# A change to a kernel

A Trainium2 kernel in raw Bass. Each change is traced through the code before it is run; then its result is given, and at the end why.

## The inputs

From the reference program:

~~~python
kernel_name = 'mk_gnn_ffn_d2_gnn_r8_2bf898'
~~~

The reference program's inputs, by name, type and shape:

~~~text
x: float32 [6250, 256]
src: int32 [106250]
dst: int32 [106250]
edge_attr_3: float32 [106250, 3]
L0_gnn_W: float32 [256, 256]
L0_gnn_a_src: float32 [8, 32]
L0_gnn_a_dst: float32 [8, 32]
L0_gnn_edge_W: float32 [256, 3]
L0_gnn_edge_b: float32 [256]
L0_gnn_bias: float32 [256]
L0_ffn_W_fx: float32 [256, 512]
L0_ffn_b_fx: float32 [512]
L0_ffn_W_x: float32 [256, 512]
L0_ffn_b_x: float32 [512]
L0_ffn_W_slice: float32 [64, 64]
L0_ffn_b_slice: float32 [64]
L0_ffn_W_q: float32 [64, 64]
L0_ffn_W_k: float32 [64, 64]
L0_ffn_W_v: float32 [64, 64]
L0_ffn_W_out: float32 [512, 256]
L0_ffn_b_out: float32 [256]
L0_ffn_temperature: float32 [1, 8, 1, 1]
L1_gnn_W_u: float32 [8, 256]
L1_gnn_b_u: float32 [8]
L1_gnn_W_v: float32 [8, 256]
L1_ffn_Wr: float32 [256, 8]
L1_ffn_br: float32 [8]
L1_ffn_ln_g: float32 [8, 256]
L1_ffn_ln_b: float32 [8, 256]
L1_ffn_W1: float32 [8, 256, 1024]
L1_ffn_b1: float32 [8, 1024]
L1_ffn_W2: float32 [8, 1024, 256]
L1_ffn_b2: float32 [8, 256]
~~~

## The kernel

This version passes the check below. Parts that the changes do not touch are left out, as marked.

~~~python
import numpy as np
import concourse.bass as bass
from concourse import mybir
from contextlib import ExitStack
F32 = mybir.dt.float32
BF16 = mybir.dt.bfloat16
I32 = mybir.dt.int32
ALU = mybir.AluOpType
ACT = mybir.ActivationFunctionType
AX = mybir.AxisListType.X
N = 6250
E = 106250
D = 256
H = 8
HD = D // H
P = 125
NT = N // P
EP = E // P
Q = 128
QT = -(-N // Q)
NPAD = QT * Q
QL = N - (QT - 1) * Q
C = 4
# ... lines 24 to 32 left out
LN_EPS = 1e-5
G = 64
FH = 8
X = 8
# ... lines 37 to 44 left out
    def link(self, ins, wait=True):
        ins.then_inc(self.sem, 1)
        self.n += 1
        if wait:
            self.wait()
# ... lines 50 to 57 left out
def over(ap, axis, n):
    a = ap.unsqueeze(axis)
    shape = list(a.shape)
    shape[axis] = n
    return a.broadcast_to(shape)
def peeled(eng, n, body):
    body(0, True)
    with eng.Fori(1, n) as u:
        body(u, False)
# ... lines 67 to 74 left out
    def sb(self, name, shape, dt=F32):
        return self.stack.enter_context(self.nc.sbuf_tensor(name, shape, dt))
    def ps(self, name, shape, dt=F32):
        return self.stack.enter_context(self.nc.psum_tensor(name, shape, dt))
# ... lines 79 to 85 left out
        self.a, self.b, self.rstd, self.nbias = (m.sb(name + s, [p, nt]) for s in ("_na", "_nb", "_rstd", "_nbias"))
    def tile(self, v, t, x):
        return v.bn_stats(self.st[:, bass.ds(t, 1), :].rearrange("p a c -> p (a c)"), x.rearrange("p a c -> p (a c)"))
    def statistics(self, eng, v, x):
        n = self.unroll
        with eng.Fori(0, self.nt // n) as u:
            for r in range(n):
                self.tile(v, n * u + r, x[:, bass.ds(n * u + r, 1), :])
    def variance(self, v, ch, done, ts=slice(None)):
        st = self.st[:, ts, :]
        a, b, rstd, nbias = (ap[:, ts] for ap in (self.a, self.b, self.rstd, self.nbias))
# ... lines 97 to 103 left out
    def scales(self, v, ch, done, ts=slice(None)):
        rstd, nbias = self.rstd[:, ts], self.nbias[:, ts]
        ch.link(v.reciprocal(rstd, rstd))
        v.tensor_tensor(nbias, nbias, rstd, ALU.mult).then_inc(done, 1)
def sort_nodes(nc, K, ins, dr):
    with ExitStack() as stack:
        m = Mem(nc, stack)
        J, R, RB, W, GT, PG, B = 2, 10, 5, 10, 10, 5, 2
# ... lines 112 to 116 left out
        norm = Norm(m, "p")
# ... lines 118 to 128 left out
        ones = m.sb("p_ones", [P, 1], BF16)
# ... lines 130 to 169 left out
        pT = [m.ps(f"o_pT{r}", [128, 2, 256]) for r in range(2)]
# ... lines 171 to 174 left out
        pW = pM[:, 64:128].rearrange("p (k c) -> p k c", k=2)
# ... lines 176 to 179 left out
        rstd, nbias = norm.rstd, norm.nbias
# ... lines 181 to 190 left out
        row_ok = m.sem("o_row_ok"); row_out = [m.sem(f"o_row_out{j}") for j in range(RB)]
# ... lines 192 to 371 left out
                ch.link(v.tensor_scalar(diag[:], K["ident"][0:QT, 0:QT], dmax[:], float(C), ALU.mult, ALU.mult))
# ... lines 373 to 377 left out
                v.tensor_copy(K["end"][:], pC[:, 0, QT:QT + 1])
                v.tensor_scalar(K["sb"][:], pC[:, 2, 0:QT], -3.0, None, ALU.add)
# ... lines 380 to 401 left out
                def normed(u, r):
                    tc = bass.ds(W * u + r, 1)
                    s.activation(xn[:, r % 2, :], x[:, tc, :].rearrange("p a c -> p (a c)"), ACT.Identity,
                                 bias=nbias[:, tc], scale=rstd[:, tc]).then_inc(xn_ok, 1)
                def turned(u, r):
                    act.wait_ge(t_ok, W * u + (r + 1))
                    s.activation(xnT[:, r % 2, :, :], pT[r % 2][:, :, 0:P], ACT.Copy).then_inc(xnT_ok, 1)
# ... lines 409 to 414 left out
                def group(u, first, last_group):
                    for r in range(W):
                        if r < W - 1 or not last_group:
                            normed(u, r + 1)
                        turned(u, r)
                        if r > 0:
                            rows(u, r - 1, first and r - 1 < RB)
                    rows(u, W - 1, False)
# ... lines 423 to 439 left out
                def turn(t, b):
                    pe.wait_ge(xn_ok, t + 1)
                    for k in range(2):
                        last = t_.transpose(pT[b][:, k, 0:P], xn[:, b, k * 128:(k + 1) * 128], K["ident"][0:P, 0:P])
                    last.then_inc(t_ok, 1)
                def product(t, b, early):
                    pe.wait_ge(xnT_ok, t + 1)
                    if not early:
                        pe.sem_inc(pace, 1)
                        pe.wait_ge(row_ok, t - 1)
                    for k in range(2):
                        last = t_.matmul(pH[b][:, 0:D + 2 * H], xnT[:, b, k, :], wx[:, k, :], start=(k == 0), stop=(k == 1))
                    last.then_inc(h_ok, 1)
                def group(u, first, last_group):
                    for r in range(W):
                        if r < W - 1 or not last_group:
                            turn(W * u + (r + 1), (r + 1) % 2)
                        product(W * u + r, r % 2, first and r < 2)
# ... lines 458 to 492 left out
def windows(nc, K, ins, dr, m, dall):
    T = lambda n: m.sem("x_" + n)
# ... lines 495 to 512 left out
    flat = lambda ap: ap.rearrange("p e c -> p (e c)")
# ... lines 514 to 516 left out
    xk = K["x"]
# ... lines 518 to 523 left out
    pW = [m.ps(f"x_pW{k}", [128, 512]) for k in range(2)]
    pB = m.ps("x_pB", [Q, 512])
    w_in = T("w_in"); bxb_ok = T("bxb_ok"); w_ok = T("w_ok"); wch = T("wch")
    g3 = lambda ap: ap.rearrange("p (h g) -> p h g", h=FH)
    def store(eng, who, mine):
# ... lines 529 to 536 left out
        def ends(g):
# ... lines 538 to 554 left out
    with nc.Block() as block:
# ... lines 556 to 631 left out
        def _(act):
# ... lines 633 to 637 left out
            act.dma_start(K["gb"][:], ins["L0_gnn_bias"].unsqueeze(0).broadcast_to([Q, D])).then_inc(w_in, 16)
# ... lines 639 to 641 left out
        def _(sp):
            at = lambda ap: sp.value_load(ap, min_val=0, max_val=CMAX - WIN)
            to = at(K["end"][:])
            sp.wait_ge(tail_ok, 1)
            sp.dma_start(to_slots(to), flat(tailw[:])).then_inc(tail_out, 16)
# ... lines 647 to 649 left out
            with sp.Fori(0, count(sp)) as f:
                sp.wait_ge(more_ok, f + 1)
                sp.sem_inc(pace, 1)
                to = at(mdest[:])
                sp.dma_start(to_slots(to), flat(more[:])).then_inc(more_out, 16)
                sp.wait_ge(more_out, 16 * f + 16)
                sp.sem_inc(stored, 1)
def graph(nc, K, ins, dr, layer):
    first_layer = layer == 0
    vscale = layer == 1
    rows_d, xk = dr[f"rows{layer}"], K["x"]
    L = f"g{layer}_"
    MW = D + H
    with ExitStack() as stack:
# ... lines 664 to 668 left out
        R = 4
        recs = m.sb(L + "recs", [Q, R, REC])
        rows = m.sb(L + "rows", [Q, R, C, RW])
        msg = m.sb(L + "msg", [Q, 2, C, MW])
# ... lines 673 to 675 left out
        accs = m.sb(L + "accs", [Q, MW])
# ... lines 677 to 679 left out
        pA = m.ps(L + "pA", [Q, 2, 512])
        pp = m.ps(L + "pp", [Q, 512])
        if first_layer:
            LW = HD + 2
            ew = m.sb(L + "ew", [128, C, D])
            prod = m.sb(L + "prod", [Q, 2, C * H, LW])
            recT = m.sb(L + "recT", [128, 2, Q])
            pE = m.ps(L + "pE", [Q, 2, C * D])
# ... lines 688 to 700 stand in the diff
        def bounds(eng, t):
            return (eng.value_load(K["ct"][0:1, bass.ds(t, 1)], min_val=0, max_val=CMAX - 2 * WIN),
                    eng.value_load(K["lt"][0:1, bass.ds(t, 1)], min_val=2, max_val=CMAX - WIN))
        def by_tile(eng, body, end):
            def tile(t, lo, last):
                body(t, lo, True, False, False)
                with eng.Fori(lo + 1, last) as i:
                    body(t, i, False, False, False)
                body(t, last, False, True, isinstance(t, int) and t == QT - 1)
                return last
            tile(0, 0, bounds(eng, 0)[1])
            with eng.Fori(1, QT - 1) as t:
                tile(t, *bounds(eng, t))
            end(tile(QT - 1, *bounds(eng, QT - 1)))
        with nc.Block() as block:
            @block.sync
            def _(sp):
                n2 = groups(sp, K)
                if first_layer:
                    sp.wait_ge(w_zero, 2)
                    for j in range(C):
                        sp.dma_start(ew[4 * j + 1:4 * j + 4, j, :], ins["L0_gnn_edge_WT"]).then_inc(w_in, 16)
                        sp.dma_start(ew[REC:REC + 1, j, :], ins["L0_gnn_edge_b"].unsqueeze(0)).then_inc(w_in, 16)
                def load(u, r):
                    sp.dma_start(recs[:, r, :], dr["slots"][:, bass.ds(4 * u + r, 1), :].rearrange("q a c -> q (a c)").bitcast(F32)).then_inc(rec_in[r], 16)
                def relay(u, r):
                    sp.wait_ge(rows_in[r], 16 * C * (u + 1))
# ... lines 728 to 733 stand in the diff
                        if first_layer:
                            sp.wait_ge(recT_ps, 4 * u + (r + 1))
                            sp.sem_inc(pace, 1)
                        load(u + 1, r)
                if first_layer:
                    for r in range(R):
                        sp.wait_ge(rec_in[r], 16 * (n2 + 3))
# ... lines 741 to 745 left out
            def _(pool):
                n2 = groups(pool, K)
                def gather(u, first):
                    for r in range(R):
                        pool.wait_ge(rec_in[r], 16 * u + 16)
                        pool.sem_inc(pace, 1)
                        if not first:
                            pool.wait_ge(msg_ok, 4 * (u - 1) + (r + 1))
# ... lines 754 to 762 left out
            def _(pe):
                t_ = nc.tensor
                n2 = groups(pe, K)
                def transpose(u, r):
                    first = isinstance(u, int) and u == 0 and r == 0
                    u, r = u + r // R, r % R
                    pe.wait_ge(rec_in[r], 16 * u + 16)
                    if not first:
                        pe.sem_inc(pace, 1)
                        pe.wait_ge(recT_ok, 4 * u + r)
                    t_.transpose(pRT[:, 0:Q], recs[:, r, :], K["ident"][:]).then_inc(recT_ps, 1)
                def encode(i, b, early):
                    pe.wait_ge(recT_ok, i + 1)
                    if not early:
                        pe.sem_inc(pace, 1)
                        pe.wait_ge(enc_free, i - 1)
                    for c in range(0, C * D, 512):
                        last = t_.matmul(pE[:, b, c:c + 512], recT[:, b, :], ew[:].rearrange("p c d -> p (c d)")[:, c:c + 512], start=True, stop=True)
                    last.then_inc(enc_ok, 1)
                def aggregate(i, b):
                    pe.wait_ge(msg_ok, i + 1)
                    pe.sem_inc(pace, 1)
                    for j in range(C):
                        t_.matmul(pA[:, b, 0:MW], K["ident"][:], msg[:, b, j, :], start=(j == 0), stop=False)
                    pe.wait_ge(acc_ok, i + 1)
                    t_.matmul(pA[:, b, 0:MW], K["ident"][:], accs[:], start=False, stop=True).then_inc(agg_ok, 1)
# ... lines 789 to 799 stand in the diff
                    pe.wait_ge(w_in, 32 * C)
                    transpose(0, 0)
                    transpose(0, 1)
# ... lines 803 to 810 stand in the diff
                def record(i, b):
                    act.wait_ge(recT_ps, i + 1)
                    act.sem_inc(pace, 1)
                    s.activation(row_of(recT[0:REC, b, :]) if not isinstance(b, int) else recT[0:REC, b, :], pRT[:, 0:Q], ACT.Copy).then_inc(recT_ok, 1)
                def lanes(t, i):
                    act.wait_ge(rows_ok, i + 1)
                    act.sem_inc(pace, 1)
# ... lines 818 to 823 stand in the diff
                        lanes(t + 1 if closes else t, i + 1)
                    act.wait_ge(dd_ok, i + 1)
                    act.sem_inc(pace, 1)
                    if vscale and not (isinstance(i, int) and i == 0):
                        act.wait_ge(agg_ok, i)
                        act.sem_inc(pace, 1)
                    d_ = row_of(dd[:, b2, :])
                    s.activation(by_chunk_head(msg[:, b2, :, :])[:, :, :, HD], d_[:, 0:C * H].rearrange("p (c h) -> p c h", h=H), ACT.Exp)
                    if vscale and opens:
                        s.activation(row_of(cs[:, b2, :]), d_[:, 0:H], ACT.Copy, scale=0.0)
                    elif vscale:
                        s.activation(row_of(cs[:, b2, :]), d_[:, C * H:], ACT.Exp)
                    s.activation(pp[:, 0:C * H], d_[:, 0:C * H], ACT.Exp).then_inc(pp_ok, 1)
# ... lines 837 to 842 stand in the diff
                    of, to = row_of(pA[:, bass.ds((i + 1) % 2, 1), 0:MW]), accs[:]
                    if opens:
                        s.activation(accf[:], of, ACT.Copy).then_inc(cs_ok, 1)
                        s.activation(to, of, ACT.Copy, scale=0.0).then_inc(acc_ok, 1)
                    else:
# ... lines 848 to 850 left out
                        of, to = by_head(of), by_head(to)
                        for h in range(H):
                            last = s.activation(to[:, h, :], of[:, h, :], ACT.Copy, scale=cs[:, 0, h:h + 1])
                        last.then_inc(acc_ok, 1)
                if first_layer:
                    act.wait_ge(w_zero, 3)
                    record(0, 0)
# ... lines 858 to 864 stand in the diff
                NL = 3
                v.memset(al[:], 0.0).then_inc(w_zero, 1)
                if first_layer:
                    v.memset(recT[:], 1.0)
                    v.memset(ew[:], 0.0).then_inc(w_zero, 1)
                v.memset(accs[:], 0.0).then_inc(w_zero, 1 if first_layer else 2)
                dve.wait_ge(w_zero, 3)
                heads = lambda ap: ap.rearrange("p (c h) -> p c h", h=H)
                def products(t, i):
                    dve.wait_ge(enc_ok, i + 1)
                    dve.sem_inc(pace, 1)
                    b2 = bass.ds(i % 2, 1)
                    to = prod[:, b2, :, 0:HD].rearrange("p a (c h) w -> p (a c) h w", h=H)
                    v.scalar_tensor_tensor(to, row_of(pE[:, b2, :]).rearrange("p (c h w) -> p c h w", c=C, h=H), 0.0,
                                           over(by_head(row_of(dall[:, bass.ds(t, 1), 0:D])), 1, C), ALU.max, ALU.mult).then_inc(enc_free, 1)
                def messages(i):
                    b2, b4 = bass.ds(i % 2, 1), bass.ds(i % R, 1)
                    dve.wait_ge(pp_ok, i + 1)
                    dve.sem_inc(pace, 1)
                    if first_layer:
                        to, of, by = by_chunk_head(msg[:, b2, :, :])[:, :, :, 0:HD], by_chunk_head(rows[:, b4, :, 0:D]), over(heads(pp[:, 0:C * H]), 3, HD)
                    else:
                        chans = lambda ap: ap.rearrange("p a c (w h) -> p (a c) w h", h=H)
                        to, of, by = chans(msg[:, b2, :, 0:D]), chans(rows[:, b4, :, 0:D]), over(heads(pp[:, 0:C * H]), 2, HD)
                    v.tensor_tensor(to, of, by, ALU.mult).then_inc(msg_ok, 1)
                def rescale(i):
                    dve.wait_ge(agg_ok, i + 1)
                    dve.sem_inc(pace, 1)
# ... lines 893 to 899 stand in the diff
                        to = row_of(xk[:, bass.ds(t, 1), :])
                        fc.link(v.tensor_tensor(by_head(to), by_head(got)[:, :, 0:HD], over(den[:], 2, HD), ALU.mult))
                        fc.link(v.tensor_tensor(to, to, row_of(dall[:, bass.ds(t, 1), RW:RX]), ALU.add))
# ... lines 903 to 911 stand in the diff
                    ch = Chain(dve, cch, i * NL)
                    alb = row_of(al[:, b2, :])
                    mnb = row_of(al[:, o2, C * H:])
                    sc = alb[:, 0:C * H]
                    if first_layer:
# ... lines 917 to 920 left out
                        ch.link(v.reduce_sum(sc, prod[:, b2, :, :].rearrange("p a g w -> p (a g) w"), axis=AX), wait=False)
                    else:
                        dve.wait_ge(rows_ok, i + 1)
                        dve.sem_inc(pace, 1)
                        ch.link(v.tensor_tensor(heads(sc), rows[:, bass.ds(i % R, 1), :, D:D + H].rearrange("p a c w -> p (a c) w"),
                                                over(row_of(sdst[:, bass.ds(t, 1), :]), 1, C), ALU.add), wait=False)
# ... lines 927 to 930 left out
                    v.tensor_tensor(heads(row_of(dd[:, b2, :])[:, 0:n * H]), heads(alb[:, 0:n * H]), over(mnb, 1, n), ALU.subtract).then_inc(dd_ok, 1)
# ... lines 932 to 941 left out
                    if vscale and opens and not start:
                        dve.wait_ge(agg_ok, i + 1)
                        dve.sem_inc(pace, 1)
                        finish(t - 1, row_of(pA[:, o2, 0:MW]))
                def end(i):
                    if vscale:
                        rescale(i)
                    dve.wait_ge(agg_ok, i + 2)
                    dve.sem_inc(pace, 1)
                    finish(QT - 1, row_of(pA[:, bass.ds(i % 2, 1), 0:MW]))
# ... lines 952 to 954 left out
def paired(eng, n, body):
    body(0, True, False)
    with eng.Fori(1, n - 1) as u:
        body(u, False, False)
    body(n - 1, False, True)
def slice_ffn(nc, K, ins, dr):
    with ExitStack() as stack:
        m = Mem(nc, stack)
        INNER = FH * G
        NU = QT // 2
        x1 = K["x"]
        swT = m.sb("f_swT", [128, 4, QT, Q])
        norm = K["norm0"]
# ... lines 968 to 970 left out
        w_in = m.sem("f_w_in")
# ... lines 972 to 975 left out
        flat = lambda ap: ap.rearrange("p a c -> p (a c)")
        with ExitStack() as s2:
            m2 = Mem(nc, s2)
            T = lambda n: m2.sem("f0_" + n)
# ... lines 980 to 1002 left out
        with ExitStack() as s2:
            m2 = Mem(nc, s2)
            T = lambda n: m2.sem("f1_" + n)
            XB, W = 6, 6
            xn = m2.sb("f1_xn", [Q, XB, D + 1])
            xnT = m2.sb("f1_xnT", [128, 2, 2, Q])
            lg = m2.sb("f1_lg", [Q, 2, INNER])
# ... lines 1010 to 1012 left out
            pT = m2.ps("f1_pT", [128, 2, 128])
# ... lines 1014 to 1019 left out
            with nc.Block() as block:
                @block.tensor
                def _(pe):
                    t_ = nc.tensor
                    def turn(u, r):
                        pe.wait_ge(xn_ok, W * u + (r + 1))
                        if not (isinstance(u, int) and u == 0 and r == 0):
                            pe.sem_inc(pace, 1)
                            pe.wait_ge(xnT_ok, W * u + r)
                        for k in range(2):
                            last = t_.transpose(pT[:, k, 0:Q], xn[:, r % XB, k * 128:(k + 1) * 128], K["ident"][0:Q, 0:Q])
                        last.then_inc(t_ok, 1)
                    def logits(u, r, early):
                        pe.wait_ge(xnT_ok, W * u + (r + 1))
                        if not early:
                            pe.sem_inc(pace, 1)
                            pe.wait_ge(sub_ok, W * u + (r - 1))
                        for k in range(2):
                            last = t_.matmul(pL[r % 2][:], xnT[:, r % 2, k, :], wc[:, k, :], start=(k == 0), stop=(k == 1))
                        last.then_inc(lg_ok, 1)
                    def group(u, first, last_group):
                        for r in range(W + 1 if last_group else W):
# ... lines 1042 to 1046 left out
                            ends = last_group and r == W
# ... lines 1048 to 1063 left out
                def _(act):
                    s = nc.scalar
                    def normed(u, r, early):
                        tc = bass.ds(W * u + r, 1)
                        if not early:
                            act.wait_ge(s_ok, W * u + (r - XB + 1))
                            act.sem_inc(pace, 1)
                        s.activation(xn[:, r % XB, 0:D], flat(x1[:, tc, :]), ACT.Identity, bias=norm.nbias[:, tc],
                                     scale=norm.rstd[:, tc]).then_inc(xn_ok, 1)
                    def turned(u, r):
                        act.wait_ge(t_ok, W * u + (r + 1))
                        s.activation(xnT[:, r % 2, :, :], pT[:, :, 0:Q], ACT.Copy).then_inc(xnT_ok, 1)
                    def keep(u, r):
                        t = W * u + r
                        act.wait_ge(s_ok, t + 1)
                        act.sem_inc(pace, 1)
                        s.activation(swT[:, :, bass.ds(t, 1), :].rearrange("p k a c -> p (k a) c"), pS[:, :, 0:Q], ACT.Copy).then_inc(swT_ok, 1)
# ... lines 1081 to 1128 left out
                    def group(u, first, last_group):
                        for r in range(W + 1 if last_group else W):
                            if r + 1 <= W or not last_group:
                                front(u, r + 1, first and r + 1 < 2)
                            back(u, r, first and r < 2)
# ... lines 1134 to 1245 left out
        with ExitStack() as s2:
            m2 = Mem(nc, s2)
            T = lambda n: m2.sem("f3_" + n)
# ... lines 1249 to 1251 left out
            RB, PB, GT, LAG = 8, 4, 7, 10
            row = m2.sb("f3_row", [Q, RB, RW])
            pY = [m2.ps(f"f3_pY{b}", [Q, 512]) for b in range(PB)]
            pT = [m2.ps(f"f3_pT{b}", [128, 2, 256]) for b in range(2)]
            pU = [m2.ps(f"f3_pU{b}", [Q, 512]) for b in range(2)]
            w_in = T("w_in"); init = T("init"); y_ok = T("y_ok"); y_used = T("y_used"); vch = T("vch")
            tile_ok = T("tile_ok"); stats = T("stats"); sq = T("sq"); rst = T("rst"); xn_ok = T("xn_ok"); t_ok = T("t_ok"); xnT_ok = T("xnT_ok"); u_ok = T("u_ok")
            row_ok = T("row_ok"); row_out = [T(f"row_out{j}") for j in range(RB)]
            ng, last_slot = QT // GT, QT + LAG + 2
            with nc.Block() as block:
# ... lines 1262 to 1278 left out
                def _(pe):
                    t_ = nc.tensor
                    def product(t):
                        if t >= PB:
                            pe.wait_ge(y_used, t - PB + 1)
                        for k in range(4):
                            last = t_.matmul(pY[t % PB][:, 0:D], swT[:, k, t, :], mm[:, k, :], start=(k == 0), stop=(k == 3))
                        last.then_inc(y_ok, 1)
                    def turn(t):
                        pe.wait_ge(xn_ok, t + 1)
                        if t >= 2:
                            pe.wait_ge(xnT_ok, t - 1)
                        for k in range(2):
                            last = t_.transpose(pT[t % 2][:, k, 0:Q], row[:, t % RB, k * 128:(k + 1) * 128], K["ident"][:])
                        last.then_inc(t_ok, 1)
# ... lines 1294 to 1310 left out
                def _(act):
# ... lines 1312 to 1316 left out
                    def normed(t):
                        act.wait_ge(rst, t // GT + 1)
                        if t >= RB:
                            act.wait_ge(row_out[t % RB], 16 * (t // RB))
                        s.activation(row[:, t % RB, 0:D], x1[:, t, :], ACT.Identity, bias=norm.nbias[:, t:t + 1],
                                     scale=norm.rstd[:, t:t + 1]).then_inc(xn_ok, 1)
                    def turned(t):
                        act.wait_ge(t_ok, t + 1)
                        if t >= 2:
                            act.wait_ge(u_ok, t - 1)
                        s.activation(xnT[:, t % 2, :, :], pT[t % 2][:, :, 0:Q], ACT.Copy).then_inc(xnT_ok, 1)
# ... lines 1328 to 1336 left out
                def _(dve):
                    v = nc.vector
                    ch = Chain(dve, vch)
                    def update(t):
# ... lines 1341 to 1343 left out
                        norm.tile(v, t, x1[:, t:t + 1, :]).then_inc(tile_ok, 1)
                    def ready(t):
                        dve.wait_ge(u_ok, t + 1)
                        v.tensor_copy(K["sdst"][:, t, :], pU[t % 2][:, H:2 * H])
                        v.tensor_tensor(row[:, t % RB, D:RW], pU[t % 2][:, 0:2 * H], bu[:], ALU.add).then_inc(row_ok, 1)
                    for p in range(last_slot):
# ... lines 1350 to 1358 left out
                        if p == LAG:
                            dve.wait_ge(w_in, 48)
                        if 0 <= p - LAG - 1 < QT:
                            ready(p - LAG - 1)
def experts(nc, K, ins, dr, out):
    with ExitStack() as stack:
        m = Mem(nc, stack)
        NU = QT // 2
        flat = lambda ap: ap.rearrange("p a c -> p (a c)")
# ... lines 1368 to 1376 left out
        with ExitStack() as s2:
            m2 = Mem(nc, s2)
# ... lines 1379 to 1391 stand in the diff
            hot = [m2.sb(f"e0_hot{k}", [Q, QT, X]) for k in range(2)]
            both = m2.sb("e0_both", [Q, QT, X])
# ... lines 1394 to 1396 left out
            tot = lg[:].rearrange("p t e -> p (t e)").rearrange("p (e t) -> p e t", e=X)
# ... lines 1398 to 1402 left out
            ends = m2.sb("e0_ends", [Q, X])
# ... lines 1404 to 1418 left out
            at_lo = m2.sb("e0_at_lo", [Q, B, Q])
            at_hi = m2.sb("e0_at_hi", [Q, B, MT])
# ... lines 1421 to 1439 stand in the diff
                    for to, nm in ((gl, "L1_ffn_ln_g"), (bl, "L1_ffn_ln_b"), (b1, "L1_ffn_b1")):
                        sp.dma_start(to[:], ins[nm].rearrange("e (k p) -> p e k", p=128), allow_slow_non_contiguous=True).then_inc(w2_in, 16)
# ... lines 1442 to 1444 left out
                    kept = dr["tok"][1:1 + NPAD, :].rearrange("(t q) c -> q t c", q=Q)
                    for g in range(QT // GT):
                        sp.wait_ge(row_ok, GT * (g + 1))
                        sp.dma_start(kept[:, g * GT:(g + 1) * GT, :], xall[:, g * GT:(g + 1) * GT, :]).then_inc(tok_out, 16)
                    sp.wait_ge(tok_out, 16 * (QT // GT + 1))
                    sp.wait_ge(w2_in, 16 * (X + 3))
# ... lines 1451 to 1477 stand in the diff
                    t_.matmul(pR[:, 0:F], K["tri"][:], full, start=True, stop=True)
                    t_.matmul(pR[:, F:F + X], K["tri"][0:QL, :], both[0:QL, QT - 1, :], start=True, stop=True)
                    t_.matmul(pC[:, 0:F], K["ones"][:], full, start=True, stop=True)
                    t_.matmul(pC[:, F:F + X], K["ones"][0:QL, :], both[0:QL, QT - 1, :], start=True, stop=True).then_inc(r_ok, 1)
# ... lines 1482 to 1487 left out
                @block.scalar
                def _(act):
# ... lines 1490 to 1544 stand in the diff
                        ch.link(v.reduce_max(best[k][:], src[:], axis=AX))
                        ch.link(v.tensor_tensor(tmp[:], src[:], over(best[k][:], 2, X), ALU.is_lt))
                        ch.link(v.scalar_tensor_tensor(tmp[:], tmp[:], float(X), over(iota_e[:], 1, QT), ALU.mult, ALU.add))
                        ch.link(v.tensor_reduce(pick[:], tmp[:], AX, ALU.min))
                        ch.link(v.tensor_tensor(hot[k][:], over(iota_e[:], 1, QT), over(pick[:], 2, X), ALU.is_equal))
                        if k == 0:
# ... lines 1551 to 1559 stand in the diff
                    v.tensor_copy(xall[:, :, D], K["pt"][:, :, 0])
                    v.tensor_copy(xall[:, :, D + 1], wgt0[:])
                    v.memset(xall[:, :, D + 3], 0.0)
                    v.tensor_tensor(xall[:, :, D + 2], best[1][:], wgt0[:], ALU.mult).then_inc(meta_ok, 1)
# ... lines 1564 to 1587 left out
                    for t in range(QT):
                        for k in range(2):
# ... lines 1590 to 1593 left out
                            v.tensor_scalar(at_hi[:, s % B, :], iota_q[:, 0:MT], hi[k][:, t:t + 1], code[k][:, t:t + 1], ALU.is_equal, ALU.mult).then_inc(at_ok, 1)
# ... lines 1595 to 1623 left out
        with ExitStack() as s2:
            m2 = Mem(nc, s2)
            T = lambda n: m2.sem("e1_" + n)
            b2 = K["x"][:, 0:X, :]
# ... lines 1628 to 1653 left out
            with nc.Block() as block:
# ... lines 1655 to 1706 left out
                def _(pe):
# ... lines 1708 to 1717 left out
                    def hidden(u, b):
                        t = 2 * u + b
                        early = isinstance(t, int) and t < 2
# ... lines 1721 to 1742 left out
                    def group(u, first, last_group):
                        for b in range(2):
                            t = 2 * u + b
                            if b == 0 or not last_group:
                                hidden(u + b, 1 - b)
                            if not last_group:
                                rows_turn(u + 1, b)
                            outputs(t, b, expert(pe, t))
# ... lines 1751 to 1755 left out
                def _(act):
# ... lines 1757 to 1778 left out
                    def group(u, first, last_group):
                        for b in range(2):
                            t = 2 * u + b
                            if not last_group:
                                affine(t + 2, b)
                            if b == 0 or not last_group:
                                units(t + 1, 1 - b)
# ... lines 1786 to 1790 left out
                def _(dve):
                    v = nc.vector
                    dve.wait_ge(b_in, 16)
                    def keep(u, b):
# ... lines 1795 to 1806 left out
                    def group(u, first, last_group):
                        for b in range(2):
# ... lines 1809 to 1814 left out
                            v.tensor_tensor(ys[:, b, :], pY[b][:], flat(b2[:, bass.ds(e, 1), :]), ALU.add).then_inc(sch, 1)
# ... lines 1816 to 1818 left out
                            v.tensor_scalar(ys[:, b, :], ys[:, b, :], wgt[:, b:b + 1], None, ALU.mult).then_inc(ys_ok, 1)
# ... lines 1820 to 1828 left out
def layouts(inputs):
    T = np.ascontiguousarray
# ... lines 1831 to 1837 left out
def program(nc, ins, out):
    with ExitStack() as stack:
        m = Mem(nc, stack)
        K = {"ident": m.sb("k_ident", [128, 128]), "tri": m.sb("k_tri", [128, 128]), "ones": m.sb("k_ones", [128, 128]),
             "iota64": m.sb("k_iota64", [128, NB]), "pt": m.sb("k_pt", [Q, QT, 4], I32), "rp": m.sb("k_rp", [Q, QT]),
             "deg": m.sb("k_deg", [Q, QT]), "ct": m.sb("k_ct", [1, QT + 2], I32),
             "lt": m.sb("k_lt", [1, QT], I32), "wt": m.sb("k_wt", [1, QT + 2], I32), "cap": m.sb("k_cap", [Q, QT]), "end": m.sb("k_end", [1, 1], I32), "sb": m.sb("k_sb", [1, QT], I32), "dc": m.sb("k_dc", [1, QT], I32)}
# ... lines 1845 to 1852 left out
        K["sdst"] = m.sb("k_sdst", [Q, QT, H])
        with ExitStack() as s2:
            m2 = Mem(nc, s2)
            K["gb"] = m2.sb("k_gb", [Q, D])
            K["wc"] = m2.sb("k_wc", [128, 2, FH * G])
            K["bc"] = m2.sb("k_bc", [Q, FH * G])
# ... lines 1859 to 1864 stand in the diff
        "L0_ffn_W_fx", "L0_ffn_b_fx", "L0_ffn_b_x", "L0_ffn_W_slice", "L0_ffn_b_slice", "L0_ffn_W_q", "L0_ffn_W_k",
        "L0_ffn_W_v", "L0_ffn_W_out", "L0_ffn_b_out", "L0_ffn_temperature", "L1_gnn_b_u", "L1_ffn_Wr", "L1_ffn_br",
# ... lines 1867 to 1881 left out
~~~

## The check

Each version is built for the chip and then run in the instruction-level simulator with its race detector on. The run must end, and the outputs must be finite and agree with the reference within bounds. A version can fail by a data race, a semaphore race, a deadlock, NaN or inf, wrong values, a read of memory that it has not written, or a refusal by the build. The simulator fills memory that was never written with NaN and refuses most reads of bytes that still belong to an earlier tile.

## Change 1, to the kernel above

~~~diff
--- before.py
+++ after.py
@@ -688,13 +688,17 @@
             pRT = m.ps(L + "pRT", [REC, 512])
             gb, norm = K["gb"], K["norm0"]
         else:
-            sdst = K["sdst"]
+            sdst, norm, wr, raw = K["sdst"], K["norm1"], K["wr"], K["raw"]
             fin = m.sb(L + "fin", [Q, D])
+            turned = m.sb(L + "turned", [128, 2, Q])
+            pT = m.ps(L + "pT", [128, 2, 256])
+            pG = m.ps(L + "pG", [Q, 512])
         S = lambda n: m.sem(L + n)
         rec_in = [S(f"rec_in{r}") for r in range(R)]; rows_in = [S(f"rows_in{r}") for r in range(R)]
         rows_ok = S("rows_ok"); w_in = S("w_in"); w_zero = S("w_zero"); pace = S("pace"); cch = S("cch"); fch = S("fch")
         recT_ps = S("recT_ps"); recT_ok = S("recT_ok"); enc_ok = S("enc_ok"); enc_free = S("enc_free"); lane_ok = S("lane_ok")
         dd_ok = S("dd_ok"); pp_ok = S("pp_ok"); cs_ok = S("cs_ok"); msg_ok = S("msg_ok"); acc_ok = S("acc_ok"); agg_ok = S("agg_ok"); x_ok = S("x_ok")
+        wr_in = S("wr_in"); turn_ok = S("turn_ok"); turned_ok = S("turned_ok"); routed = S("routed"); kept = S("kept"); moved = S("moved")
         row_of = lambda ap: ap.rearrange("p a h -> p (a h)")
         by_head = lambda ap: ap.rearrange("p (h w) -> p h w" if first_layer else "p (w h) -> p h w", h=H)
         by_chunk_head = lambda ap: ap.rearrange("p a c (h w) -> p (a c) h w" if first_layer else "p a c (w h) -> p (a c) h w", h=H)
@@ -728,6 +732,8 @@
                     sp.sem_inc(rows_ok, 1)
                 for r in range(R):
                     load(0, r)
+                if not first_layer:
+                    sp.dma_start(wr[:], ins["L1_ffn_Wr"].rearrange("(k p) e -> p k e", p=128)).then_inc(wr_in, 16)
                 with sp.Fori(0, n2 + (2 if first_layer else 1)) as u:
                     for r in range(R):
                         relay(u, r)
@@ -789,11 +795,44 @@
                 def group(u, first):
                     for r in range(R):
                         i = 4 * u + r
-                        if first_layer:
-                            encode(i + 2, r % 2, False)
-                            transpose(u, r + 3)
+                        encode(i + 2, r % 2, False)
+                        transpose(u, r + 3)
                         if not (first and r == 0):
                             aggregate(i - 1, (r - 1) % 2)
+                def total(i):
+                    b2 = bass.ds(i % 2, 1)
+                    sums = row_of(pA[:, b2, 0:MW])
+                    pe.wait_ge(msg_ok, i + 1)
+                    pe.sem_inc(pace, 1)
+                    for j in range(C):
+                        t_.matmul(sums, K["ident"][:], row_of(msg[:, b2, j, :]), start=(j == 0), stop=False)
+                    pe.wait_ge(acc_ok, i + 1)
+                    pe.sem_inc(pace, 1)
+                    t_.matmul(sums, K["ident"][:], accs[:], start=False, stop=True).then_inc(agg_ok, 1)
+                def turn(t):
+                    pe.wait_ge(x_ok, t + 1)
+                    pe.sem_inc(pace, 1)
+                    for k in range(2):
+                        last = t_.transpose(pT[:, k, 0:Q], fin[:, k * 128:(k + 1) * 128], K["ident"][:])
+                    last.then_inc(turn_ok, 1)
+                def route(t):
+                    pe.wait_ge(turned_ok, t + 1)
+                    pe.sem_inc(pace, 1)
+                    pe.wait_ge(kept, t + 1)
+                    pe.sem_inc(pace, 1)
+                    for k in range(2):
+                        last = t_.matmul(pG[:, 0:X], turned[:, k, :], wr[:, k, :], start=(k == 0), stop=(k == 1))
+                    last.then_inc(routed, 1)
+                def body(t, i, opens, closes, ends):
+                    before = closes and not (isinstance(t, int) and t == 0)
+                    if before:
+                        turn(t - 1)
+                    total(i)
+                    if before:
+                        route(t - 1)
+                def end(i):
+                    turn(QT - 1)
+                    route(QT - 1)
                 pe.wait_ge(w_zero, 3)
                 t_.matmul(pA[:, 1, 0:MW], K["ident"][:], accs[:], start=True, stop=True).then_inc(agg_ok, 1)
                 if first_layer:
@@ -803,8 +842,13 @@
                     encode(0, 0, True)
                     transpose(0, 2)
                     encode(1, 1, True)
-                peeled(pe, n2 + 2, group)
-                aggregate(4 * n2 + 7, 1)
+                    peeled(pe, n2 + 2, group)
+                    aggregate(4 * n2 + 7, 1)
+                else:
+                    t_.matmul(pG[:, 0:X], K["ident"][:], K["ident"][:, 0:X], start=True, stop=True).then_inc(routed, 1)
+                    pe.sem_inc(turn_ok, 1)
+                    pe.wait_ge(wr_in, 16)
+                    by_tile(pe, body, end)
             @block.scalar
             def _(act):
                 s = nc.scalar
@@ -818,6 +862,18 @@
                     to = prod[:, bass.ds(i % 2, 1), :, :].rearrange("p a (c h) w -> p (a c) h w", h=H)
                     s.activation(to[:, :, :, HD], rows[:, bass.ds(i % R, 1), :, D:D + H].rearrange("p a c w -> p (a c) w"), ACT.Copy)
                     s.activation(to[:, :, :, HD + 1], over(row_of(dall[:, bass.ds(t, 1), D + H:RW]), 1, C), ACT.Copy).then_inc(lane_ok, 1)
+                def move(t):
+                    act.wait_ge(x_ok, t + 1)
+                    act.sem_inc(pace, 1)
+                    s.activation(row_of(xk[:, bass.ds(t, 1), :]), fin[:], ACT.Copy).then_inc(moved, 1)
+                def flip(t):
+                    act.wait_ge(turn_ok, t + 2)
+                    act.sem_inc(pace, 1)
+                    s.activation(turned[:], pT[:, :, 0:Q], ACT.Copy).then_inc(turned_ok, 1)
+                def keep(t):
+                    act.wait_ge(routed, t + 2)
+                    act.sem_inc(pace, 1)
+                    s.activation(row_of(raw[:, bass.ds(t + 1, 1), :]), pG[:, 0:X], ACT.Copy).then_inc(kept, 1)
                 def body(t, i, opens, closes, ends):
                     b2 = bass.ds(i % 2, 1)
                     if first_layer and not ends:
@@ -837,6 +893,11 @@
                     if first_layer:
                         record(i + 3, bass.ds((i + 1) % 2, 1))
                     if vscale:
+                        if closes and not (isinstance(t, int) and t == 0):
+                            move(t - 1)
+                            flip(t - 1)
+                        if opens and not (isinstance(t, int) and t == 0):
+                            keep(t - 2)
                         return
                     act.wait_ge(agg_ok, i + 1)
                     act.sem_inc(pace, 1)
@@ -858,7 +919,15 @@
                     record(1, 1)
                     record(2, 0)
                     lanes(0, 0)
-                by_tile(act, body, lambda n: None)
+                if vscale:
+                    act.sem_inc(moved, 1)
+                def end(i):
+                    if vscale:
+                        keep(QT - 2)
+                        move(QT - 1)
+                        flip(QT - 1)
+                        keep(QT - 1)
+                by_tile(act, body, end)
             @block.vector
             def _(dve):
                 v = nc.vector
@@ -893,7 +962,7 @@
                     of = by_head(row_of(pA[:, bass.ds((i + 1) % 2, 1), 0:MW]))
                     v.tensor_tensor(by_head(accs[:]), of, over(row_of(cs[:, bass.ds(i % 2, 1), :]), 2, HD + 1), ALU.mult).then_inc(acc_ok, 1)
                 def finish(t, got):
-                    fc = Chain(dve, fch, (5 if first_layer else 3) * t)
+                    fc = Chain(dve, fch, (5 if first_layer else 4) * t)
                     fc.link(v.tensor_scalar(den[:], by_head(got)[:, :, HD], 1e-10, None, ALU.max))
                     fc.link(v.reciprocal(den[:], den[:]))
                     if first_layer:
@@ -903,9 +972,13 @@
                         fc.link(v.tensor_tensor(to, to, gb[:], ALU.add))
                         norm.tile(v, t, xk[:, bass.ds(t, 1), :]).then_inc(x_ok, 1)
                     else:
+                        dve.wait_ge(moved, t + 1)
+                        dve.sem_inc(pace, 1)
+                        dve.wait_ge(turn_ok, t + 1)
+                        dve.sem_inc(pace, 1)
                         fc.link(v.tensor_tensor(heads(fin[:]), heads(got[:, 0:D]), over(den[:], 1, HD), ALU.mult))
-                        to = row_of(xk[:, bass.ds(t, 1), :])
-                        v.tensor_tensor(to, to, fin[:], ALU.add).then_inc(x_ok, 1)
+                        fc.link(v.tensor_tensor(fin[:], fin[:], row_of(xk[:, bass.ds(t, 1), :]), ALU.add))
+                        norm.tile(v, t, fin[:].unsqueeze(1)).then_inc(x_ok, 1)
                 def body(t, i, opens, closes, ends):
                     start = isinstance(i, int) and i == 0
                     b2, o2 = bass.ds(i % 2, 1), bass.ds((i + 1) % 2, 1)
@@ -1379,13 +1452,11 @@
             T = lambda n: m2.sem("e0_" + n)
             x3 = K["x"]
             xall = m2.sb("e0_xall", [Q, QT, XW])
-            xt = xall[:, :, 0:D]
-            xrow = m2.sb("e0_xrow", [Q, 2, D])
             GT = 7
-            norm1, norm2 = Norm(m2, "e0a", Q, QT, 7), Norm(m2, "e0b", Q, QT, 7)
-            wr = m2.sb("e0_wr", [128, 2, X])
+            norm1, wr, raw = K["norm1"], K["wr"], K["raw"][:, 1:1 + QT, :]
+            scale = m2.sb("e0_scale", [Q, QT])
+            bias = m2.sb("e0_bias", [Q, QT])
             br = m2.sb("e0_br", [Q, X])
-            xtT = m2.sb("e0_xtT", [128, 2, 2, Q])
             lg = m2.sb("e0_lg", [Q, QT, X])
             l2 = m2.sb("e0_l2", [Q, QT, X])
             tmp = m2.sb("e0_tmp", [Q, QT, X])
@@ -1421,19 +1492,17 @@
             code_i = m2.sb("e0_code_i", [Q, MT], I32)
             second_i = m2.sb("e0_second_i", [Q, MT], I32)
             pL = m2.ps("e0_pL", [Q, 512])
-            pT = [m2.ps(f"e0_pT{b}", [128, 2, 128]) for b in range(2)]
-            pG = [m2.ps(f"e0_pG{b}", [Q, X]) for b in range(2)]
+            pW = m2.ps("e0_pW", [Q, 512])
             pR = m2.ps("e0_pR", [Q, 512])
             pC = m2.ps("e0_pC", [Q, 512])
             w_in = T("w_in"); x_out = T("x_out"); iotas = T("iotas")
             vch = T("vch"); stats1 = T("stats1"); sq1 = T("sq1"); rst1 = T("rst1"); stats2 = T("stats2"); sq2 = T("sq2"); rst2 = T("rst2")
-            xt_ok = T("xt_ok"); t_ok = T("t_ok"); xtT_ok = T("xtT_ok"); g_ok = T("g_ok"); g_used = T("g_used"); pace = T("pace")
+            sums_ok = T("sums_ok")
             both_ok = T("both_ok"); r_ok = T("r_ok"); e_in = T("e_in"); e_out = T("e_out"); row_ok = T("row_ok"); meta_ok = T("meta_ok"); pad_ok = T("pad_ok"); tok_out = T("tok_out")
             at_ok = T("at_ok"); listed = T("listed"); pch = T("pch")
             with nc.Block() as block:
                 @block.sync
                 def _(sp):
-                    sp.dma_start(wr[:], ins["L1_ffn_Wr"].rearrange("(k p) e -> p k e", p=128)).then_inc(w_in, 16)
                     sp.dma_start(br[:], ins["L1_ffn_br"].unsqueeze(0).broadcast_to([Q, X])).then_inc(w_in, 16)
                     for e in range(X):
                         sp.dma_start(w2[:, e, :, :], ins["L1_ffn_W2"][e].rearrange("(k p) o -> p k o", p=128)).then_inc(w2_in, 16)
@@ -1451,27 +1520,9 @@
                 @block.tensor
                 def _(pe):
                     t_ = nc.tensor
-                    pe.wait_ge(w_in, 32)
-                    def turn(t, b):
-                        pe.wait_ge(xt_ok, t + 1)
-                        for k in range(2):
-                            last = t_.transpose(pT[b][:, k, 0:Q], xrow[:, b, k * 128:(k + 1) * 128], K["ident"][0:Q, 0:Q])
-                        last.then_inc(t_ok, 1)
-                    def product(t, b, early):
-                        pe.wait_ge(xtT_ok, t + 1)
-                        if not early:
-                            pe.sem_inc(pace, 1)
-                            pe.wait_ge(g_used, t - 1)
-                        for k in range(2):
-                            last = t_.matmul(pG[b][:], xtT[:, b, k, :], wr[:, k, :], start=(k == 0), stop=(k == 1))
-                        last.then_inc(g_ok, 1)
-                    def group(u, first, last_group):
-                        for b in range(3 if last_group else 2):
-                            if b < 2 or not last_group:
-                                turn(2 * u + (b + 1), (b + 1) % 2)
-                            product(2 * u + b, b % 2, first)
-                    turn(0, 0)
-                    paired(pe, NU, group)
+                    for k in range(2):
+                        last = t_.matmul(pW[:, 0:X], K["ones"][:], wr[:, k, :], start=(k == 0), stop=(k == 1))
+                    last.then_inc(sums_ok, 1)
                     pe.wait_ge(both_ok, 1)
                     full = both[:, 0:QT - 1, :].rearrange("p t e -> p (t e)")
                     F = (QT - 1) * X
@@ -1490,55 +1541,35 @@
                     s = nc.scalar
                     act.wait_ge(stats1, 1)
                     s.activation(norm1.rstd[:], norm1.rstd[:], ACT.Sqrt).then_inc(sq1, 1)
-                    act.wait_ge(rst1, 1)
-                    def normed(t, b):
-                        tc = bass.ds(t, 1)
-                        s.activation(xrow[:, b, :], flat(x3[:, tc, :]), ACT.Identity, bias=norm1.nbias[:, tc], scale=norm1.rstd[:, tc])
-                        s.activation(flat(xt[:, tc, :]), flat(x3[:, tc, :]), ACT.Identity, bias=norm1.nbias[:, tc],
-                                     scale=norm1.rstd[:, tc]).then_inc(xt_ok, 1)
-                    def turned(t, b, early):
-                        act.wait_ge(t_ok, t + 1)
-                        if not early:
-                            act.sem_inc(pace, 1)
-                            act.wait_ge(g_ok, t - 1)
-                        s.activation(xtT[:, b, :, :], pT[b][:, :, 0:Q], ACT.Copy).then_inc(xtT_ok, 1)
-                    def group(u, first, last_group):
-                        for b in range(3 if last_group else 2):
-                            if b < 2 or not last_group:
-                                normed(2 * u + (b + 1), (b + 1) % 2)
-                            turned(2 * u + b, b % 2, first)
-                    normed(0, 0)
-                    paired(act, NU, group)
                     act.wait_ge(stats2, 1)
-                    s.activation(norm2.rstd[:], norm2.rstd[:], ACT.Sqrt).then_inc(sq2, 1)
+                    s.activation(scale[:], scale[:], ACT.Sqrt).then_inc(sq2, 1)
+                    act.wait_ge(rst2, 1)
+                    for t in range(QT):
+                        s.activation(xall[:, t, 0:D], x3[:, t, :], ACT.Identity, bias=bias[:, t:t + 1],
+                                     scale=scale[:, t:t + 1]).then_inc(row_ok, 1)
                     act.wait_ge(e_in, 1)
                     s.activation(best[1][:], best[1][:], ACT.Exp).then_inc(e_out, 1)
-                    act.wait_ge(rst2, 1)
-                    for t in range(QT):
-                        s.activation(xall[:, t, 0:D], xall[:, t, 0:D], ACT.Identity, bias=norm2.nbias[:, t:t + 1],
-                                     scale=norm2.rstd[:, t:t + 1]).then_inc(row_ok, 1)
                 @block.vector
                 def _(dve):
                     v = nc.vector
                     ch = Chain(dve, vch)
-                    norm1.statistics(dve, v, x3)
-                    ch.link(v.memset(norm1.a[:], 0.0))
                     norm1.variance(v, ch, stats1)
                     dve.wait_ge(sq1, 1)
                     norm1.scales(v, ch, rst1)
-                    dve.wait_ge(w_in, 32)
-                    def logits(t, b):
-                        dve.wait_ge(xt_ok, t + 1)
-                        norm2.tile(v, t, xt[:, bass.ds(t, 1), :])
-                        dve.wait_ge(g_ok, t + 1)
-                        dve.sem_inc(pace, 1)
-                        v.tensor_tensor(lg[:, bass.ds(t, 1), :].rearrange("p a c -> p (a c)"), pG[b][:], br[:], ALU.add).then_inc(g_used, 1)
-                    with dve.Fori(0, NU) as u:
-                        for b in range(2):
-                            logits(2 * u + b, b)
-                    logits(QT - 1, 0)
-                    ch.link(v.memset(norm2.a[:], 0.0))
-                    norm2.variance(v, ch, stats2)
+                    ch.link(v.tensor_tensor(scale[:], norm1.a[:], norm1.rstd[:], ALU.mult))
+                    ch.link(v.tensor_tensor(scale[:], scale[:], norm1.rstd[:], ALU.mult))
+                    v.tensor_scalar(scale[:], scale[:], LN_EPS, None, ALU.add).then_inc(stats2, 1)
+                    dve.wait_ge(sums_ok, 1)
+                    dve.wait_ge(w_in, 16)
+                    dve.wait_ge(rst1, 1)
+                    v.tensor_tensor(lg[:], raw, over(norm1.rstd[:], 2, X), ALU.mult)
+                    ch.link(v.tensor_tensor(tmp[:], over(pW[:, 0:X], 1, QT), over(norm1.nbias[:], 2, X), ALU.mult))
+                    ch.link(v.tensor_tensor(tmp[:], tmp[:], over(br[:], 1, QT), ALU.add))
+                    dve.wait_ge(sq2, 1)
+                    ch.link(v.reciprocal(scale[:], scale[:]))
+                    v.tensor_tensor(bias[:], norm1.nbias[:], scale[:], ALU.mult)
+                    ch.link(v.tensor_tensor(lg[:], lg[:], tmp[:], ALU.add))
+                    v.tensor_tensor(scale[:], scale[:], norm1.rstd[:], ALU.mult).then_inc(rst2, 1)
                     dve.wait_ge(iotas, 5)
                     src = lg
                     for k in range(2):
@@ -1551,9 +1582,7 @@
                             ch.link(v.scalar_tensor_tensor(l2[:], hot[0][:], -BIG, lg[:], ALU.mult, ALU.add))
                             src = l2
                     v.tensor_tensor(both[:], hot[0][:], hot[1][:], ALU.add).then_inc(both_ok, 1)
-                    dve.wait_ge(sq2, 1)
                     v.tensor_tensor(best[1][:], best[1][:], best[0][:], ALU.subtract).then_inc(e_in, 1)
-                    norm2.scales(v, ch, rst2)
                     dve.wait_ge(e_out, 1)
                     ch.link(v.tensor_scalar(wgt0[:], best[1][:], 1.0, None, ALU.add))
                     ch.link(v.reciprocal(wgt0[:], wgt0[:]))
@@ -1859,6 +1888,9 @@
             K["norm0"] = Norm(m2, "k_f", Q, QT, 7)
             graph(nc, K, ins, dr, 0)
             slice_ffn(nc, K, ins, dr)
+        K["norm1"] = Norm(m, "k_e", Q, QT, 7)
+        K["wr"] = m.sb("k_wr", [128, 2, X])
+        K["raw"] = m.sb("k_raw", [Q, 1 + QT, X])
         graph(nc, K, ins, dr, 1)
         experts(nc, K, ins, dr, out)
 _INS = ["x", "src", "dst", "edge_attr_3", "L0_gnn_W", "L0_gnn_a_src", "L0_gnn_a_dst", "L0_gnn_edge_b", "L0_gnn_bias",
~~~

### Trace

1. The hunks in order.
   - Layer 1 of `graph` gains `turned` [128,2,Q], `pT` and `pG` (one 2 KiB bank each), and the names `norm`, `wr`, `raw`.
   - Six semaphores are added: `wr_in`, `turn_ok`, `turned_ok`, `routed`, `kept`, `moved`.
   - SP loads `wr`.
   - PE: `group` serves layer 0 only. Layer 1 runs `by_tile` with `total`, `turn`, `route`.
   - ACT gains `move`, `flip`, `keep` and an `end`.
   - DVE `finish`: the chain base becomes 4*t, it has two new waits, the sum stays in `fin`, and bn_stats reads `fin`.
   - `experts`: the transpose and product loops, `norm2`, `xrow`, `xtT` go. `pW`, `scale`, `bias`, `sums_ok` come, PE's `w_in` wait goes, and DVE's drops from 32 to 16.
   - `program` allocates `norm1`, `wr`, `raw` [Q,1+QT,X].

2. PSUM and SBUF. Printed layer 1 banks: pA 2, pp 1, pT 1, pG 1, so 5 of 8. In `experts`, pL, pW, pR, pC take one each. Outside e0, SBUF gains are 1 KiB of `turned` plus about 3.5 KiB held in `m`. In e0 more than 4 KiB (`xrow`, `xtT`) and two norms leave. The full total cannot be formed.

3. Does PE in layer 1 run the right number of chunks? Before, PE aggregated 0 to 4*n2+7, and DVE's `end(i)` waited for `agg_ok` i+2. The passing pair had to match, so the last i is 4*n2+7. `by_tile` walks the same `ct`/`lt` as ACT and DVE. `total(i)` writes `pA[i % 2]` and reads `msg[i % 2]`, the slots the old static code used. Counts: the opening matmul gives `agg_ok` 1, `total(i)` makes i+2. Unchanged.

4. Operands of `total`. `row_of(msg[:, b2, j, :])` is [Q,1,MW] flattened to [Q,MW], and `sums` is [Q,MW] inside one bank. fp32 output, start at j=0, stop on the `accs` term. Register offsets stand in dim 1, not in the partitions. Legal.

5. Is `fin` protected? `finish(t)` waits `moved` t+1 and `turn_ok` t+1. Each starts with one manual increment; `move(s)` and `turn(s)` bring them to s+2. Trip t=0: both 1, passes. Trip t=1: needs 2, hence `move(0)` and `turn(0)`. Trip 48: needs 49, hence move(47), turn(47). Both readers are finished before the overwrite. bn_stats reads `fin` before `x_ok`, on which both readers wait, so that read is also ordered.

6. The chain: links are max, reciprocal, mult, add: four, matching `4 * t`. `norm.tile` carries `x_ok`, and its input is completed by the fourth link's wait. `fin[:].unsqueeze(1)` is [Q,1,D], the shape `tile` rearranges.

7. `xk[t]`: DVE's add reads it before `x_ok`, and ACT's `move(t)` writes it after `act.wait_ge(x_ok, t + 1)`. Ordered.

8. `pT`, `turned`, `pG`. `flip(s)` waits `turn_ok` s+2, exactly `turn(s)`. `turn(s+1)` overwrites pT after PE waited `turned_ok` s+1 in `route(s)`. `route(s)` waits `kept` s+1. `keep(-1)` comes when tile 1 opens: it waits `routed` 1, given by the dummy matmul, writes raw[0], and makes `kept` 1. So `route(0)` may go. `keep(s)` waits `routed` s+2 and frees both `pG` and `turned`; on ACT it precedes `flip(s+1)`. Middle s=20: routed 22, raw[21], kept 22. Last: `keep(48)` writes raw[49], inside 50 rows. The slice `1:1 + QT` drops the dummy.

9. Is there a cycle? At the close of tile t PE runs `turn(t-1)`, needing `x_ok` t. DVE issues `finish(t-1)` when tile t opens, needing `agg_ok` for the preceding chunk, `move(t-2)` and `turn(t-2)`, all earlier. ACT's `flip(t-1)` follows its Exp of the closing chunk and needs that turn only. `total(last)` needs `pp` of that chunk, already issued by ACT, and a rescale. `route(t-1)` follows. ACT's `keep(t-1)` follows the next opening chunk's Exp. `by_tile` gives opens and closes to separate bodies, so they never coincide.

10. The end: ACT `keep(47)` waits for `route(47)`, after PE's last `total`, which needs DVE's `rescale(i)` in `end`. That rescale needs nothing from `keep`. DVE then finishes 48 with `moved` 49 from `move(47)`, already issued. PE turn(48), ACT move(48), flip(48), PE route(48) with kept 49 from keep(47), ACT keep(48). It drains.

11. `wr`: `pe.wait_ge(wr_in, 16)` precedes any route. Its manual `turn_ok` increment precedes that wait, and `turn(0)` is later in PE order; no wait can be met by a rival increment.

12. Algebra in `experts`. Normalised x is x*rstd+nbias, so its product with Wr is rstd*raw + nbias*colsum. `pW` sums both k halves of `wr` over partitions by `K["ones"]`. Adding `br` gives the logits. For the second norm the mean is 0 and the variance is var*rstd², so scale is 1/sqrt(var*rstd²+eps), times rstd, and bias is nbias times that inverse root. Correct if `norm1.a` ends as the variance. The lines of `variance` that fill it are left out.

13. Does losing `memset(norm1.a)` matter? Its link also waited out the last bn_stats; now these lie in an earlier Block. Whether `variance` depends on a zeroed `a` is not printed; the array appears there as scratch.

14. DVE ordering in e0: the Trainium skill says a same-engine read after write needs a semaphore. `wait_ge(rst1, 1)` precedes every read of nbias. The lg product is followed by two linked ops on the strict FIFO before its read. The reciprocal of scale is linked before `bias`. `lg` add is linked before the loop. `bias` precedes the scale product whose `rst2` ACT awaits. One PSUM tensor, pW, is read per instruction.

15. ACT now does its rows before `e_in`; it needs only rst2, so DVE's later `e_out` wait is met. `stats2` and `sq2` alternate cleanly with rst2. `w_in` has one printed DMA left, 16. Unseen uses of removed names cannot be judged.

16. Weighing: all handshakes close by count. The riskiest new access is DVE overwriting `fin` under two readers, closed by `dve.wait_ge(moved, t + 1)` and `dve.wait_ge(turn_ok, t + 1)`. What remains is the content of `norm1.a` and rounding near routing ties. The forecast is that the version passes.

Verdict before the run: it passes the check (chance of passing: 79 in 100).

### Result

The version passed the check. It also gave the right result on a Trainium2 chip.

## Why change 1 passed

A near version failed with a data race:

~~~text
RaceCondition: Single-core race (core 0)
WRITE(g1_accs) without proper synchronization with prior op READ(g1_accs) which is PE instruction #3322, but this WRITE is only synchronized with PE instructions through #3321.
Prior Instruction I-9588 :  PE Matmult out=[dt.float32@g1_pG_set:[[512, 128], [1, 8]]] in=[dt.float32@g1_accs_set:[[264, 128], [1, 8]], dt.float32@k_ident_set:[[128, 128], [1, 128]]] start_tensor_calc=True stop_tensor_calc=True tile_size=(128, 128) tile_position=(0, 0)  update:S[g1_routed]++1
[cut]
~~~

From that version to this one:

~~~diff
--- before.py
+++ after.py
@@ -846,5 +846,5 @@
                     aggregate(4 * n2 + 7, 1)
                 else:
-                    t_.matmul(pG[:, 0:X], K["ident"][:], accs[:, 0:X], start=True, stop=True).then_inc(routed, 1)
+                    t_.matmul(pG[:, 0:X], K["ident"][:], K["ident"][:, 0:X], start=True, stop=True).then_inc(routed, 1)
                     pe.sem_inc(turn_ok, 1)
                     pe.wait_ge(wr_in, 16)
~~~

The weak place is the added dummy matmul that primes `routed`. It reads no storage that another engine soon rewrites: both operands are `K["ident"]`.

In the near version its moving operand was `accs[:, 0:X]`. The message names that matmul, PE #3322, by its `g1_accs` input, its `g1_pG` output and its `g1_routed` increment. The conflicting write is ordered only through #3321, likely the opening matmul into `pA[:, 1, 0:MW]`, which increments `agg_ok`. The writer is unnamed. It is likely the DVE's first `rescale(0)`, whose `dve.wait_ge(agg_ok, i + 1)` asks for 1. That value shows the opening matmul finished, and says nothing of the next one. The write to `accs` may therefore start under the dummy's read.

The opening matmul also reads `accs`, but its own `agg_ok` increment covers that read. With `K["ident"]` in the dummy, no read of `accs` stands between that increment and the first rescale, and no printed line of this layer writes the identity.

The rule comes from the code and the message: a wait for a PE matmul's increment covers a PE read only if that increment is on the reading instruction or a later one of in-order PE. The skill pages likewise put completion on the producing instruction's own increment.

The trace in hindsight. No step decided the operand question. Step 8 says `routed` 1 is "given by the dummy matmul" and never asks what that matmul reads; step 3 counts `agg_ok` 1 without its neighbour. The handshake counts in steps 5 to 11 recount correctly with QT = 49.

Step 14 is false in "two linked ops": three stand between the `lg` product and its read, namely the `tmp` multiply, the `tmp` add and the reciprocal. Step 2 is false in "more than 4 KiB (`xrow`, `xtT`)": 2048 + 2048 = 4096 bytes exactly.

Steps 12 and 13 rest on the left-out lines of `variance`; the pass settles the doubt about `norm1.a` and the one about routing ties for the tested inputs. Step 2's open space total is settled too.

To carry over. When a change adds a priming matmul next to an existing one, check each of its operands as well as its output: a later writer whose wait counts only the earlier matmul's semaphore does not cover the added read.
